# A change to a kernel

A Trainium2 kernel in Tile for eight cores. Each change is traced through the code before it is run; then its result is given, and at the end why.

## The inputs

From the reference program:

~~~python
kernel_name = 'mk_adaln_d1_jaxref_r4_6be65d'
~~~

The reference program's inputs, by name, type and shape, before any split over the cores:

~~~text
L0_attn_x: bfloat16 [2, 2048, 256]
L0_attn_Wq: bfloat16 [256, 256]
L0_attn_Wk: bfloat16 [256, 256]
L0_attn_Wv: bfloat16 [256, 256]
L0_attn_Wo: bfloat16 [256, 256]
L0_ffn_w1s: bfloat16 [256, 1024]
L0_ffn_w2s: bfloat16 [256, 1024]
L0_ffn_w3s: bfloat16 [1024, 256]
L0_ffn_W1: bfloat16 [8, 256, 1024]
L0_ffn_W2: bfloat16 [8, 256, 1024]
L0_ffn_W3: bfloat16 [8, 1024, 256]
L0_ffn_Wg: bfloat16 [256, 8]
L0_c: bfloat16 [2, 256]
L0_wmod: bfloat16 [256, 1536]
~~~

## The kernel

This version passes the check below.

~~~python
import numpy as np
import concourse.bass as bass
from concourse import mybir
from concourse.kernels.custom_comms.mesh import tile_mesh_allgather_device
F32 = mybir.dt.float32
F32R = mybir.dt.float32r
BF = mybir.dt.bfloat16
I32 = mybir.dt.int32
AF = mybir.ActivationFunctionType
OP = mybir.AluOpType
AX = mybir.AxisListType
PSUM = bass.MemoryType.PSUM
C = 112
NE = 8
WB = 6
SHIFT = 35.0
def input_shard_spec():
    return {"L0_c": ("core_a", None)}
def kernel(tc, ins, outs):
    nc = tc.nc
    V, A, G, T, SY = nc.vector, nc.scalar, nc.gpsimd, nc.tensor, nc.sync
    mm = T.matmul
    x_d = ins["L0_attn_x"][:, :, :].rearrange("b s d -> (b s) d")
    out_d = outs[0][:, :, :].rearrange("b s d -> (b s) d")
    pid = nc.partition_id()
    with (
        tc.tile_pool(name="const", bufs=1) as cp,
        tc.tile_pool(name="wts", bufs=1) as wp,
        tc.tile_pool(name="work", bufs=1) as kp,
        tc.tile_pool(name="ps", bufs=1, space=PSUM) as pp,
        tc.tile_pool(name="tmp", bufs=2) as at,
    ):
        def bank(i, shape, dtype=F32):
            return pp.tile(shape, dtype, name=f"b{i}", tag=f"b{i}", bufs=1)
        rot = {"m": 0, "s": 0}
        def mbank(shape, dtype=F32):
            rot["m"] += 1
            return bank(6 + rot["m"] % 2, shape, dtype)
        def sbank(shape, dtype=F32, n=5):
            rot["s"] += 1
            return bank(rot["s"] % n, shape, dtype)
        ak_cm = tc.tile_pool(name="akeep", bufs=1)
        ak = ak_cm.__enter__()
        xt = kp.tile([128, 5, 256], BF, name="xt")
        halo = ((pid * 4 + 31) % 32) * 128
        cT = cp.tile([128, 2], BF, name="cT")
        SY.dma_start(cT[:], ins["L0_c"][:, :].rearrange("o (k p) -> p (o k)", p=128))
        SY.dma_start(xt[:, 0, :], x_d[bass.ds(halo, 128), :])
        SY.dma_start(xt[:, 1:5, :], x_d[bass.ds(pid * 512, 512), :].rearrange("(n p) d -> p n d", p=128))
        wmod = ak.tile([128, 2, 1536], BF, name="wmod")
        wmod_d = ins["L0_wmod"][:, :].rearrange("(k p) d -> p k d", p=128)
        A.dma_start(wmod[:, :, 0:512], wmod_d[:, :, 0:512])
        wnat = {}
        for n in ("Wq", "Wk", "Wv"):
            wnat[n] = ak.tile([128, 2, 256], BF, name="nat" + n)
            (A if n != "Wv" else SY).dma_start(wnat[n][:], ins["L0_attn_" + n][:, :].rearrange("(k p) d -> p k d", p=128))
        flag_t = nc.inline_tensor(np.repeat(np.array([[0.0], [1], [1], [1], [0], [1], [1], [1]], np.float32), 128, 1))
        flag = cp.tile([128, 1], F32, name="flag")
        SY.dma_start(flag[:], flag_t[bass.ds(pid, 1), :].rearrange("a p -> p a"))
        wnat["Wo"] = ak.tile([128, 2, 256], BF, name="natWo")
        SY.dma_start(wnat["Wo"][:], ins["L0_attn_Wo"][:, :].rearrange("(k p) d -> p k d", p=128))
        SY.dma_start(wmod[:, :, 512:1536], wmod_d[:, :, 512:1536])
        wg = cp.tile([128, 2, 8], BF, name="wg")
        SY.dma_start(wg[:], ins["L0_ffn_Wg"][:, :].rearrange("(k p) e -> p k e", p=128))
        w1, w2, w3 = [], [], []
        def load_ffn(e):
            w1.append(wp.tile([128, 2, 1024], BF, name="w1", tag="w1", bufs=WB))
            w2.append(wp.tile([128, 2, 1024], BF, name="w2", tag="w2", bufs=WB))
            w3.append(wp.tile([128, 8, 256], BF, name="w3", tag="w3", bufs=WB))
            if e == 0:
                a, b, c = ins["L0_ffn_w1s"][:, :], ins["L0_ffn_w2s"][:, :], ins["L0_ffn_w3s"][:, :]
            else:
                a, b, c = (ins["L0_ffn_" + n][e - 1, :, :] for n in ("W1", "W2", "W3"))
            SY.dma_start(w1[e][:], a.rearrange("(k p) n -> p k n", p=128))
            SY.dma_start(w2[e][:], b.rearrange("(k p) n -> p k n", p=128))
            SY.dma_start(w3[e][:], c.rearrange("(k p) n -> p k n", p=128))
        ones = cp.tile([128, 128], F32, name="ones")
        V.memset(ones[:], 1.0)
        warm = cp.tile([128, 1], F32, name="warm")
        A.activation(warm[:], ones[:, 0:1], AF.Exp)
        identb = cp.tile([128, 128], BF, name="identb")
        G.affine_select(identb[:], ones[:], [[1, 128]], OP.is_equal, 0.0, base=0, channel_multiplier=-1)
        identf = cp.tile([128, 128], F32, name="identf")
        V.tensor_copy(identf[:], identb[:])
        pio = cp.tile([128, 2], I32, name="pio")
        G.iota(pio[:], [[0, 2]], base=0, channel_multiplier=1)
        V.tensor_scalar(pio[:], pio[:], 4, 1, OP.logical_shift_right, OP.bitwise_and)
        eo = cp.tile([128, 2], F32, name="eo")
        V.tensor_copy(eo[:, 1:2], pio[:, 1:2])
        V.tensor_scalar(eo[:, 0:1], pio[:, 0:1], -1.0, 1.0, OP.mult, OP.add)
        maskU = cp.tile([128, 2, 128], mybir.dt.int8, name="maskU")
        G.affine_select(maskU[:], ones[:].unsqueeze(1).to_broadcast([128, 2, 128]), [[0, 2], [-1, 128]], OP.is_gt, 0.0, base=0, channel_multiplier=1)
        nhalf = cp.tile([128, 5], F32, name="nhalf")
        G.memset(nhalf[:], -0.5)
        gbc = kp.tile([128, 2, 256], F32, name="gbc")
        mod8 = kp.tile([128, 8], F32, name="mod8")
        x2 = kp.tile([128, 4, 256], F32, name="x2")
        h2n = kp.tile([128, 4, 256], BF, name="h2n")
        h2Th = kp.tile([128, 2, 512], BF, name="h2Th")
        oh = kp.tile([128, 4, 8], BF, name="oh")
        S = kp.tile([128, 4, NE * C], BF, name="S")
        outt = kp.tile([128, 4, 256], BF, name="outt")
        slot = kp.tile([128, 4], F32, name="slot")
        posv = kp.tile([128, 4], F32, name="posv")
        rc = kp.tile([128, 4, 16], F32, name="rc")
        acts = kp.tile([128, 8, 512], BF, name="acts")
        V1 = ak.tile([128, 5, 16, 32], F32, name="V1")
        Dv = ak.tile([128, 4, 16, 32], F32, name="Dv")
        q_eo = ak.tile([128, 2, 4, 2, 128], F32, name="q_eo")
        kT = ak.tile([128, 2, 640], F32, name="kT")
        cf = cp.tile([128, 2], F32, name="cf")
        V.tensor_copy(cf[:], cT[:])
        ce = cp.tile([128, 2], F32, name="ce")
        A.activation(ce[:], cf[:], AF.Exp, scale=-1.0)
        V.tensor_scalar(ce[:], ce[:], 1.0, None, OP.add)
        sc = cp.tile([128, 2], F32, name="sc")
        V.reciprocal(ce[:], ce[:])
        V.tensor_tensor(sc[:], cf[:], ce[:], OP.mult)
        s3 = cp.tile([128, 2, 3], BF, name="s3")
        sr = cp.tile([128, 2], F32, name="sr")
        V.tensor_copy(s3[:, :, 0], sc[:])
        V.tensor_tensor(sr[:], sc[:], s3[:, :, 0], OP.subtract)
        V.tensor_copy(s3[:, :, 1], sr[:])
        V.tensor_tensor(sr[:], sr[:], s3[:, :, 1], OP.subtract)
        V.tensor_copy(s3[:, :, 2], sr[:])
        def mods(a0, ms):
            mps = mbank([128, 4, 3])
            for a, m in enumerate(ms):
                for fh in range(2):
                    for kh in range(2):
                        mm(mps[:, 2 * a + fh, :], wmod[:, kh, m * 256 + fh * 128 : m * 256 + fh * 128 + 128], s3[:, kh, :], start=kh == 0, stop=kh == 1)
            V.tensor_reduce(mod8[:, a0 : a0 + 4], mps[:], AX.X, OP.add)
            V.tensor_scalar(mod8[:, a0 + 2 : a0 + 4], mod8[:, a0 + 2 : a0 + 4], 1.0, None, OP.add)
        mods(0, (0, 1))
        SA, CA, SB, CB = (lambda k: mod8[:, 0 + k : 1 + k]), (lambda k: mod8[:, 2 + k : 3 + k]), (lambda k: mod8[:, 4 + k : 5 + k]), (lambda k: mod8[:, 6 + k : 7 + k])
        st = ak.tile([128, 5, 6], F32, name="st")
        mv = ak.tile([128, 5, 2], F32, name="mv")
        rs = ak.tile([128, 5], F32, name="rs")
        xn = ak.tile([128, 5, 256], F32, name="xn")
        def ln1(lo, hi):
            for i in range(lo, hi):
                V.bn_stats(st[:, i, :], xt[:, i, :])
                V.bn_aggr(mv[:, i, :], st[:, i, :])
            V.tensor_scalar(rs[:, lo:hi], mv[:, lo:hi, 1], 1e-5, None, OP.add)
            G.tensor_tensor(rs[:, lo:hi], rs[:, lo:hi], nhalf[:, lo:hi], OP.pow)
            for i in range(lo, hi):
                V.tensor_scalar(xn[:, i, :], xt[:, i, :], mv[:, i, 0:1], rs[:, i : i + 1], OP.subtract, OP.mult)
        WT = {}
        def wtrans(n):
            wps = mbank([128, 2, 256], BF)
            if n == "Wo":
                nat = ak.tile([128, 2, 256], BF, name="wop")
                for o2 in range(2):
                    for k in range(2):
                        ks = slice(k * 128, k * 128 + 128)
                        G.tensor_copy(nat[:, o2, ks].rearrange("p (r j d) -> p r j d", r=2, j=4), wnat[n][:, o2, ks].rearrange("p (j r d) -> p r j d", j=4, r=2))
            else:
                nat = wnat[n]
            for kh in range(2):
                for o2 in range(2):
                    src = nat[:, o2, kh * 128 : kh * 128 + 128]
                    T.transpose(wps[:, kh, o2 * 128 : o2 * 128 + 128], src, identb[:])
            WT[n] = kp.tile([128, 2, 256], BF, name="T" + n)
            A.copy(WT[n][:], wps[:])
        V.memset(V1[:, 1:5, :, 16:32], 1.0)
        def proj(lo, hi):
            n = (hi - lo) * 128
            hh = []
            for kh in range(2):
                hp = sbank([128, n])
                for i in range(lo, hi):
                    T.transpose(hp[:, (i - lo) * 128 : (i - lo) * 128 + 128], xn[:, i, kh * 128 : kh * 128 + 128], identf[:])
                hf = at.tile([128, n], F32, name="hf", tag="hf", bufs=4)
                hi_ = at.tile([128, n], BF, name="hi_", tag="hi_", bufs=4)
                lo_ = at.tile([128, n], BF, name="lo_", tag="lo_", bufs=4)
                A.activation(hf[:], hp[:], AF.Identity, bias=SA(kh), scale=CA(kh))
                A.copy(hi_[:], hf[:])
                V.tensor_tensor(lo_[:], hf[:], hi_[:], OP.subtract)
                hh += [(kh, hi_), (kh, lo_)]
            c0 = max(lo, 1)
            off = (c0 - lo) * 128
            for t in range(2):
                ps = sbank([128, n])
                for z, (kh, w) in enumerate(hh):
                    mm(ps[:], WT["Wk"][:, kh, t * 128 : t * 128 + 128], w[:], start=z == 0, stop=z == 3)
                A.copy(kT[:, t, lo * 128 : hi * 128], ps[:])
                ps = sbank([128, n - off])
                for z, (kh, w) in enumerate(hh):
                    mm(ps[:], WT["Wq"][:, kh, t * 128 : t * 128 + 128], w[:, off:n], start=z == 0, stop=z == 3)
                psv = ps[:].rearrange("p (c q) -> p c q", q=128)
                A.activation(q_eo[:, t, c0 - 1 : hi - 1, 0, :], psv, AF.Copy, scale=eo[:, 0:1])
                V.tensor_scalar(q_eo[:, t, c0 - 1 : hi - 1, 1, :], psv, eo[:, 1:2], None, OP.mult)
            for i in range(lo, hi):
                ps = sbank([128, 256])
                for z, (kh, w) in enumerate(hh):
                    mm(ps[:], w[:, (i - lo) * 128 : (i - lo) * 128 + 128], WT["Wv"][:, kh, :], start=z == 0, stop=z == 3)
                psv = ps[:].rearrange("p (h d) -> p h d", d=16)
                if i == 0:
                    V.tensor_scalar(V1[:, 0, :, 0:16], psv, flag[:, 0:1], None, OP.mult)
                    V.tensor_scalar(V1[:, 0, :, 16:32], ones[:, 0:16].unsqueeze(1).to_broadcast([128, 16, 16]), flag[:, 0:1], None, OP.mult)
                else:
                    A.copy(V1[:, i, :, 0:16], psv)
                    G.tensor_tensor(Dv[:, i - 1], V1[:, i], V1[:, i - 1], OP.subtract)
        OTs, P_ = {}, {}
        def scores(g):
            c, t = divmod(g, 2)
            Sb = [sbank([128, 2, 2, 128]) for _ in range(4)]
            for w in range(2):
                for j in range(4):
                    r = slice(32 * j, 32 * j + 32)
                    mm(Sb[j][:, w], kT[r, t, (c + w) * 128 : (c + w) * 128 + 128], q_eo[r, t, c], start=True, stop=True)
            P_[g] = []
            for jp in range(2):
                P = at.tile([128, 2, 2, 128], F32, name="P", tag="P", bufs=4)
                PL = at.tile([128, 2, 2, 128], F32, name="PL", tag="PL", bufs=4)
                for jj in range(2):
                    b = Sb[2 * jp + jj]
                    V.copy_predicated(b[:, 1], maskU[:], b[:, 0])
                    A.activation(P[:, jj], b[:, 1], AF.Exp, bias=-SHIFT, scale=0.25)
                G.affine_select(PL[:], P[:], [[0, 2], [0, 2], [1, 128]], OP.is_ge, 0.0, base=0, channel_multiplier=-1)
                P_[g].append((P, PL))
        def pv(g):
            c, t = divmod(g, 2)
            if t == 0:
                OTs[c] = bank(5, [128, 4, 128])
            OT = OTs[c]
            for par in range(2):
                for z in range(2):
                    for j in range(4):
                        h = 8 * t + 2 * j + par
                        P = P_[g][j // 2][z]
                        mm(OT[32 * j : 32 * j + 32, 2 * t + par, :], (V1, Dv)[z][:, c, h, :], P[:, j % 2, par, :], start=z == 0, stop=z == 1, tile_position=(0, 32 * j), skip_group_check=True)
        def post(c):
            OT = OTs[c]
            o32 = at.tile([128, 4, 128], F32, name="o32", tag="o32", bufs=2)
            A.copy(o32[:], OT[:])
            oT = mbank([128, 4, 4, 32])
            for u in range(4):
                T.transpose(oT[:, u], o32[:, u, :], identf[:])
            V.reciprocal(rc[:, c, :].rearrange("p (u j) -> p u j", u=4), oT[:, :, :, 16])
            on = at.tile([128, 16, 16], F32, name="on", tag="on", bufs=2)
            V.tensor_tensor(on[:], oT[:].rearrange("p u j d -> p (u j) d")[:, :, 0:16], rc[:, c, :].unsqueeze(2).to_broadcast([128, 16, 16]), OP.mult)
            oTT = mbank([128, 2, 128])
            for k in range(2):
                T.transpose(oTT[:, k, :], on[:].rearrange("p h d -> p (h d)")[:, k * 128 : k * 128 + 128], identf[:])
            onh = at.tile([128, 2, 128], BF, name="onh", tag="onh", bufs=2)
            onl = at.tile([128, 2, 128], BF, name="onl", tag="onl", bufs=2)
            A.copy(onh[:], oTT[:])
            V.tensor_tensor(onl[:], oTT[:], onh[:], OP.subtract)
            xp = mbank([128, 256])
            for z in range(4):
                mm(xp[:], (onh, onl)[z // 2][:, z % 2, :], WT["Wo"][:, z % 2, :], start=z == 0, stop=z == 3)
            xg = at.tile([128, 256], F32, name="xg", tag="xg", bufs=2)
            V.tensor_tensor(xg[:], xp[:], gbc[:, 0, :], OP.mult)
            V.tensor_tensor(x2[:, c, :], xg[:], xt[:, c + 1, :], OP.add)
            st2 = at.tile([128, 6], F32, name="st2", tag="st2", bufs=2)
            mv2 = at.tile([128, 2], F32, name="mv2", tag="mv2", bufs=2)
            r2 = at.tile([128, 1], F32, name="r2", tag="r2", bufs=2)
            V.bn_stats(st2[:], x2[:, c, :])
            V.bn_aggr(mv2[:], st2[:])
            V.tensor_scalar(r2[:], mv2[:, 1:2], 1e-5, None, OP.add)
            G.tensor_tensor(r2[:], r2[:], nhalf[:, 0:1], OP.pow)
            hn = at.tile([128, 256], F32, name="hn", tag="hn", bufs=2)
            V.tensor_scalar(hn[:], x2[:, c, :], mv2[:, 0:1], r2[:, 0:1], OP.subtract, OP.mult)
            G.tensor_copy(h2n[:, c, :], hn[:])
            tps = mbank([128, 2, 128])
            for kh in range(2):
                T.transpose(tps[:, kh, :], hn[:, kh * 128 : kh * 128 + 128], identf[:])
            hnT = at.tile([128, 2, 128], F32, name="hnT", tag="hnT", bufs=2)
            A.copy(hnT[:], tps[:])
            cs = slice(c * 128, c * 128 + 128)
            for kh in range(2):
                A.activation(h2Th[:, kh, cs], tps[:, kh, :], AF.Identity, bias=SB(kh), scale=CB(kh))
            lg = mbank([128, 8])
            for kh in range(2):
                mm(lg[:], hnT[:, kh, :], wgc[:, kh, :], start=kh == 0, stop=kh == 1)
            lgs = at.tile([128, 8], F32, name="lgs", tag="lgs", bufs=2)
            V.tensor_tensor(lgs[:], lg[:], lgb[:], OP.add)
            mx = at.tile([128, 8], F32, name="mx", tag="mx", bufs=2)
            mi = at.tile([128, 8], mybir.dt.uint32, name="mi", tag="mi", bufs=2)
            V.max(mx[:], lgs[:])
            V.max_index(mi[:], mx[:], lgs[:])
            mf = at.tile([128, 1], F32, name="mf", tag="mf", bufs=2)
            V.tensor_copy(mf[:], mi[:, 0:1])
            V.tensor_scalar(oh[:, c, :], iota8[:], mf[:, 0:1], None, OP.is_equal)
            pos = mbank([128, 8])
            for c2 in range(c + 1):
                mm(pos[:], Ub[:] if c2 == c else onesb[:], oh[:, c2, :], start=c2 == 0, stop=c2 == c)
            pj = at.tile([128, 8], F32, name="pj", tag="pj", bufs=2)
            V.scalar_tensor_tensor(pj[:], pos[:], 0.0, oh[:, c, :], OP.add, OP.mult, accum_out=posv[:, c : c + 1])
            V.scalar_tensor_tensor(slot[:, c : c + 1], mf[:], float(C), posv[:, c : c + 1], OP.mult, OP.add)
            V.tensor_scalar(S[:, c, :], iotar[:], slot[:, c : c + 1], None, OP.is_equal)
        ln1(0, 2)
        for n in ("Wk", "Wq", "Wv"):
            wtrans(n)
        proj(0, 2)
        scores(0)
        ln1(2, 5)
        proj(2, 4)
        pv(0)
        scores(1)
        wtrans("Wo")
        mods(4, (3, 4))
        gps = mbank([128, 2, 256])
        for a, m in enumerate((2, 5)):
            n = 0
            for kh in range(2):
                for i in range(3):
                    mm(gps[:, a, :], s3[:, kh, i : i + 1].to_broadcast([128, 128]), wmod[:, kh, m * 256 : m * 256 + 256], start=n == 0, stop=n == 5)
                    n += 1
        gm = ak.tile([128, 2, 256], F32, name="gm")
        A.activation(gm[:], gps[:], AF.Abs, scale=2.0)
        V.tensor_scalar(gbc[:], gps[:], 0.0, 0.5, OP.is_ge, OP.subtract)
        V.scalar_tensor_tensor(gbc[:], gm[:], 0.5, gbc[:], OP.max, OP.mult)
        wgf = cp.tile([128, 2, 8], F32, name="wgf")
        V.tensor_copy(wgf[:], wg[:])
        wgc = cp.tile([128, 2, 8], F32, name="wgc")
        lgb = cp.tile([128, 8], F32, name="lgb")
        lgp = mbank([128, 8])
        for kh in range(2):
            V.tensor_scalar(wgc[:, kh, :], wg[:, kh, :], CB(kh), None, OP.mult)
            mm(lgp[:], SB(kh).to_broadcast([128, 128]), wgf[:, kh, :], start=kh == 0, stop=kh == 1)
        V.tensor_copy(lgb[:], lgp[:])
        for e in range(9):
            load_ffn(e)
        Ub = cp.tile([128, 128], BF, name="Ub")
        G.affine_select(Ub[:], ones[:], [[1, 128]], OP.is_gt, 0.0, base=0, channel_multiplier=-1)
        onesb = cp.tile([128, 128], BF, name="onesb")
        G.memset(onesb[:], 1.0)
        iotar = cp.tile([128, NE * C], F32, name="iotar")
        G.iota(iotar[:], [[1, NE * C]], base=0, channel_multiplier=0, allow_small_or_imprecise_dtypes=True)
        iotap = cp.tile([128, NE], F32, name="iotap")
        G.iota(iotap[:], [[C, NE]], base=0, channel_multiplier=1, allow_small_or_imprecise_dtypes=True)
        iota8 = cp.tile([128, NE], F32, name="iota8")
        G.iota(iota8[:], [[1, NE]], base=0, channel_multiplier=0, allow_small_or_imprecise_dtypes=True)
        scores(2)
        pv(1)
        post(0)
        proj(4, 5)
        scores(3)
        pv(2)
        scores(4)
        pv(3)
        post(1)
        scores(5)
        pv(4)
        scores(6)
        pv(5)
        post(2)
        scores(7)
        pv(6)
        pv(7)
        post(3)
        def geglu(g_ps, u_ps, dst, shape):
            hg = at.tile(shape, BF, name="hg", tag="hg", bufs=3)
            A.activation(hg[:], g_ps, AF.Gelu)
            V.tensor_tensor(dst, hg[:], u_ps, OP.mult)
        for hf in range(2):
            cs = slice(256 * hf, 256 * hf + 256)
            for i in range(8):
                gu = sbank([128, 2, 256])
                for a, w in enumerate((w1, w2)):
                    for kh in range(2):
                        mm(gu[:, a, :], w[0][:, kh, i * 128 : i * 128 + 128], h2Th[:, kh, cs], start=kh == 0, stop=kh == 1)
                geglu(gu[:, 0, :], gu[:, 1, :], acts[:, i, cs], [128, 256])
        ak_cm.__exit__(None, None, None)
        with tc.tile_pool(name="ffn", bufs=1) as fk, tc.tile_pool(name="ffw", bufs=2) as fw:
            every = fk.tile([128, 8, 1024], BF, name="every")
            ST = fk.tile([128, NE, 512], BF, name="ST")
            xe = fk.tile([128, 2, NE, C], BF, name="xe")
            for hf in range(2):
                for kh in range(2):
                    gx = mbank([128, 4, C])
                    for c in range(4):
                        mm(gx[:], h2n[:, c, kh * 128 : kh * 128 + 128], S[:, c, hf * 4 * C : (hf + 1) * 4 * C], start=c == 0, stop=c == 3)
                    V.tensor_scalar(xe[:, kh, 4 * hf : 4 * hf + 4, :], gx[:], CB(kh), SB(kh), OP.mult, OP.add)
            acc = [bank(4 + i, [128, 2, 256]) for i in range(2)]
            for c in range(4):
                for i in range(8):
                    mm(acc[c // 2][:, c % 2, :], acts[:, i, c * 128 : c * 128 + 128], w3[0][:, i, :], start=(i == 0 and c % 2 == 0), stop=False, skip_group_check=True)
            sbc = mbank([128, 512])
            for c in range(4):
                mm(sbc[:, c * 128 : c * 128 + 128], slot[:, c : c + 1].to_broadcast([128, 128]), identf[:], start=True, stop=True)
            sbs = fk.tile([128, 512], F32, name="sbs")
            A.copy(sbs[:], sbc[:])
            acte = {}
            def gate_up(e):
                act = acte[e] = fw.tile([128, 8, C], BF, name="act", tag="act", bufs=2)
                for gi in range(2):
                    gp = sbank([128, 4, C], n=4)
                    up = sbank([128, 4, C], n=4)
                    for ps, w in ((gp, w1), (up, w2)):
                        for ii in range(4):
                            for kh in range(2):
                                i = 4 * gi + ii
                                mm(ps[:, ii, :], w[e + 1][:, kh, i * 128 : i * 128 + 128], xe[:, kh, e, :], start=kh == 0, stop=kh == 1)
                    geglu(gp[:], up[:], act[:, 4 * gi : 4 * gi + 4, :], [128, 4, C])
            def down(e):
                V.tensor_scalar(ST[:, e, :], sbs[:], iotap[:, e : e + 1], None, OP.is_equal)
                yp = mbank([C, 256])
                for i in range(8):
                    mm(yp[:], acte[e][:, i, :], w3[e + 1][:, i, :], start=i == 0, stop=i == 7)
                y = fw.tile([C, 256], BF, name="y", tag="y", bufs=2)
                A.copy(y[:], yp[:])
                for c in range(4):
                    mm(acc[c // 2][:, c % 2, :], ST[0:C, e, c * 128 : c * 128 + 128], y[:], start=False, stop=e == NE - 1, skip_group_check=True)
            gate_up(0)
            for e in range(1, NE):
                gate_up(e)
                down(e - 1)
            down(NE - 1)
            for c in range(4):
                t_ = fw.tile([128, 256], F32, name="t_", tag="t_", bufs=2)
                V.tensor_tensor(t_[:], acc[c // 2][:, c % 2, :], gbc[:, 1, :], OP.mult)
                V.tensor_tensor(outt[:, c, :], t_[:], x2[:, c, :], OP.add)
            tile_mesh_allgather_device(tc, every[:], outt[:].rearrange("p c d -> p (c d)"), "R p f -> S p R f", replica_groups=[list(range(8))])
            SY.dma_start(out_d.rearrange("(r c p) d -> p r c d", r=8, c=4), every[:].rearrange("p r (c d) -> p r c d", c=4))
~~~

## The check

Each version is built for the chip and then run in the instruction-level simulator with its race detector on. The run must end, and the outputs must be finite and agree with the reference within bounds. A version can fail by a data race, a semaphore race, a deadlock, NaN or inf, wrong values, a read of memory that it has not written, or a refusal by the build. The simulator fills memory that was never written with NaN and refuses most reads of bytes that still belong to an earlier tile. Tile gives a tile its slot at its first write; tiles of one tag take their slots in the order in which the code first writes them, while other ready work may be reordered; a deadlock over slots is found when the kernel is built.

## Change 1, to the kernel above

~~~diff
--- before.py
+++ after.py
@@ -13,6 +13,7 @@
 C = 112
 NE = 8
 WB = 6
+NWARM = 8
 SHIFT = 35.0
 def input_shard_spec():
     return {"L0_c": ("core_a", None)}
@@ -44,23 +45,24 @@
         xt = kp.tile([128, 5, 256], BF, name="xt")
         halo = ((pid * 4 + 31) % 32) * 128
         cT = cp.tile([128, 2], BF, name="cT")
-        SY.dma_start(cT[:], ins["L0_c"][:, :].rearrange("o (k p) -> p (o k)", p=128))
+        wmod = ak.tile([128, 2, 1536], BF, name="wmod")
+        wmod_d = ins["L0_wmod"][:, :].rearrange("(k p) d -> p k d", p=128)
+        flag = cp.tile([128, 1], F32, name="flag")
+        wg = cp.tile([128, 2, 8], BF, name="wg")
+        wnat = {n: ak.tile([128, 2, 256], BF, name="nat" + n) for n in ("Wq", "Wk", "Wv", "Wo")}
+        flag_t = nc.inline_tensor(np.repeat(np.array([[0.0], [1], [1], [1], [0], [1], [1], [1]], np.float32), 128, 1))
+        def load_w(eng, n):
+            eng.dma_start(wnat[n][:], ins["L0_attn_" + n][:, :].rearrange("(k p) d -> p k d", p=128))
+        A.dma_start(cT[:], ins["L0_c"][:, :].rearrange("o (k p) -> p (o k)", p=128))
+        A.dma_start(wmod[:, :, 0:512], wmod_d[:, :, 0:512])
         SY.dma_start(xt[:, 0, :], x_d[bass.ds(halo, 128), :])
         SY.dma_start(xt[:, 1:5, :], x_d[bass.ds(pid * 512, 512), :].rearrange("(n p) d -> p n d", p=128))
-        wmod = ak.tile([128, 2, 1536], BF, name="wmod")
-        wmod_d = ins["L0_wmod"][:, :].rearrange("(k p) d -> p k d", p=128)
-        A.dma_start(wmod[:, :, 0:512], wmod_d[:, :, 0:512])
-        wnat = {}
-        for n in ("Wq", "Wk", "Wv"):
-            wnat[n] = ak.tile([128, 2, 256], BF, name="nat" + n)
-            (A if n != "Wv" else SY).dma_start(wnat[n][:], ins["L0_attn_" + n][:, :].rearrange("(k p) d -> p k d", p=128))
-        flag_t = nc.inline_tensor(np.repeat(np.array([[0.0], [1], [1], [1], [0], [1], [1], [1]], np.float32), 128, 1))
-        flag = cp.tile([128, 1], F32, name="flag")
+        load_w(SY, "Wk")
+        load_w(SY, "Wq")
+        load_w(SY, "Wv")
         SY.dma_start(flag[:], flag_t[bass.ds(pid, 1), :].rearrange("a p -> p a"))
-        wnat["Wo"] = ak.tile([128, 2, 256], BF, name="natWo")
-        SY.dma_start(wnat["Wo"][:], ins["L0_attn_Wo"][:, :].rearrange("(k p) d -> p k d", p=128))
+        load_w(SY, "Wo")
         SY.dma_start(wmod[:, :, 512:1536], wmod_d[:, :, 512:1536])
-        wg = cp.tile([128, 2, 8], BF, name="wg")
         SY.dma_start(wg[:], ins["L0_ffn_Wg"][:, :].rearrange("(k p) e -> p k e", p=128))
         w1, w2, w3 = [], [], []
         def load_ffn(e):
@@ -74,24 +76,29 @@
             SY.dma_start(w1[e][:], a.rearrange("(k p) n -> p k n", p=128))
             SY.dma_start(w2[e][:], b.rearrange("(k p) n -> p k n", p=128))
             SY.dma_start(w3[e][:], c.rearrange("(k p) n -> p k n", p=128))
+        ET = mybir.EngineType
+        manual = tc.manual_schedule(engines={ET.PE, ET.Activation, ET.DVE, ET.Pool})
+        manual.__enter__()
         ones = cp.tile([128, 128], F32, name="ones")
         V.memset(ones[:], 1.0)
         warm = cp.tile([128, 1], F32, name="warm")
         A.activation(warm[:], ones[:, 0:1], AF.Exp)
+        wsrc = cp.tile([128, 512], BF, name="wsrc")
+        V.memset(wsrc[:], 0.0)
         identb = cp.tile([128, 128], BF, name="identb")
         G.affine_select(identb[:], ones[:], [[1, 128]], OP.is_equal, 0.0, base=0, channel_multiplier=-1)
         identf = cp.tile([128, 128], F32, name="identf")
-        V.tensor_copy(identf[:], identb[:])
+        G.affine_select(identf[:], ones[:], [[1, 128]], OP.is_equal, 0.0, base=0, channel_multiplier=-1)
         pio = cp.tile([128, 2], I32, name="pio")
         G.iota(pio[:], [[0, 2]], base=0, channel_multiplier=1)
         V.tensor_scalar(pio[:], pio[:], 4, 1, OP.logical_shift_right, OP.bitwise_and)
         eo = cp.tile([128, 2], F32, name="eo")
         V.tensor_copy(eo[:, 1:2], pio[:, 1:2])
         V.tensor_scalar(eo[:, 0:1], pio[:, 0:1], -1.0, 1.0, OP.mult, OP.add)
+        nhalf = cp.tile([128, 5], F32, name="nhalf")
+        G.memset(nhalf[:], -0.5)
         maskU = cp.tile([128, 2, 128], mybir.dt.int8, name="maskU")
         G.affine_select(maskU[:], ones[:].unsqueeze(1).to_broadcast([128, 2, 128]), [[0, 2], [-1, 128]], OP.is_gt, 0.0, base=0, channel_multiplier=1)
-        nhalf = cp.tile([128, 5], F32, name="nhalf")
-        G.memset(nhalf[:], -0.5)
         gbc = kp.tile([128, 2, 256], F32, name="gbc")
         mod8 = kp.tile([128, 8], F32, name="mod8")
         x2 = kp.tile([128, 4, 256], F32, name="x2")
@@ -108,6 +115,9 @@
         Dv = ak.tile([128, 4, 16, 32], F32, name="Dv")
         q_eo = ak.tile([128, 2, 4, 2, 128], F32, name="q_eo")
         kT = ak.tile([128, 2, 640], F32, name="kT")
+        wps = bank(4, [128, 512])
+        for _ in range(NWARM):
+            mm(wps[:], wsrc[:, 0:128], wsrc[:], start=True, stop=True)
         cf = cp.tile([128, 2], F32, name="cf")
         V.tensor_copy(cf[:], cT[:])
         ce = cp.tile([128, 2], F32, name="ce")
@@ -123,31 +133,29 @@
         V.tensor_copy(s3[:, :, 1], sr[:])
         V.tensor_tensor(sr[:], sr[:], s3[:, :, 1], OP.subtract)
         V.tensor_copy(s3[:, :, 2], sr[:])
-        def mods(a0, ms):
-            mps = mbank([128, 4, 3])
+        def mods(a0, ms, mps):
             for a, m in enumerate(ms):
                 for fh in range(2):
                     for kh in range(2):
                         mm(mps[:, 2 * a + fh, :], wmod[:, kh, m * 256 + fh * 128 : m * 256 + fh * 128 + 128], s3[:, kh, :], start=kh == 0, stop=kh == 1)
             V.tensor_reduce(mod8[:, a0 : a0 + 4], mps[:], AX.X, OP.add)
             V.tensor_scalar(mod8[:, a0 + 2 : a0 + 4], mod8[:, a0 + 2 : a0 + 4], 1.0, None, OP.add)
-        mods(0, (0, 1))
         SA, CA, SB, CB = (lambda k: mod8[:, 0 + k : 1 + k]), (lambda k: mod8[:, 2 + k : 3 + k]), (lambda k: mod8[:, 4 + k : 5 + k]), (lambda k: mod8[:, 6 + k : 7 + k])
         st = ak.tile([128, 5, 6], F32, name="st")
         mv = ak.tile([128, 5, 2], F32, name="mv")
         rs = ak.tile([128, 5], F32, name="rs")
         xn = ak.tile([128, 5, 256], F32, name="xn")
-        def ln1(lo, hi):
+        def ln1a(lo, hi):
             for i in range(lo, hi):
                 V.bn_stats(st[:, i, :], xt[:, i, :])
                 V.bn_aggr(mv[:, i, :], st[:, i, :])
             V.tensor_scalar(rs[:, lo:hi], mv[:, lo:hi, 1], 1e-5, None, OP.add)
             G.tensor_tensor(rs[:, lo:hi], rs[:, lo:hi], nhalf[:, lo:hi], OP.pow)
+        def ln1b(lo, hi):
             for i in range(lo, hi):
                 V.tensor_scalar(xn[:, i, :], xt[:, i, :], mv[:, i, 0:1], rs[:, i : i + 1], OP.subtract, OP.mult)
         WT = {}
-        def wtrans(n):
-            wps = mbank([128, 2, 256], BF)
+        def wtrans(n, wps, eng):
             if n == "Wo":
                 nat = ak.tile([128, 2, 256], BF, name="wop")
                 for o2 in range(2):
@@ -158,57 +166,57 @@
                 nat = wnat[n]
             for kh in range(2):
                 for o2 in range(2):
-                    src = nat[:, o2, kh * 128 : kh * 128 + 128]
-                    T.transpose(wps[:, kh, o2 * 128 : o2 * 128 + 128], src, identb[:])
+                    T.transpose(wps[:, kh, o2 * 128 : o2 * 128 + 128], nat[:, o2, kh * 128 : kh * 128 + 128], identb[:])
             WT[n] = kp.tile([128, 2, 256], BF, name="T" + n)
-            A.copy(WT[n][:], wps[:])
-        V.memset(V1[:, 1:5, :, 16:32], 1.0)
-        def proj(lo, hi):
+            (A.copy if eng is A else eng.tensor_copy)(WT[n][:], wps[:])
+        hl = {}
+        def hT(lo, hi, hps):
             n = (hi - lo) * 128
-            hh = []
+            hf = at.tile([128, 2, n], F32, name="hf", tag="hf", bufs=2)
+            hh = at.tile([128, 2, n], BF, name="hh", tag="hh", bufs=2)
+            hlo = at.tile([128, 2, n], BF, name="hlo", tag="hlo", bufs=2)
             for kh in range(2):
-                hp = sbank([128, n])
                 for i in range(lo, hi):
-                    T.transpose(hp[:, (i - lo) * 128 : (i - lo) * 128 + 128], xn[:, i, kh * 128 : kh * 128 + 128], identf[:])
-                hf = at.tile([128, n], F32, name="hf", tag="hf", bufs=4)
-                hi_ = at.tile([128, n], BF, name="hi_", tag="hi_", bufs=4)
-                lo_ = at.tile([128, n], BF, name="lo_", tag="lo_", bufs=4)
-                A.activation(hf[:], hp[:], AF.Identity, bias=SA(kh), scale=CA(kh))
-                A.copy(hi_[:], hf[:])
-                V.tensor_tensor(lo_[:], hf[:], hi_[:], OP.subtract)
-                hh += [(kh, hi_), (kh, lo_)]
+                    T.transpose(hps[kh][:, (i - lo) * 128 : (i - lo) * 128 + 128], xn[:, i, kh * 128 : kh * 128 + 128], identf[:])
+            A.activation(hf[:, 0], hps[0], AF.Identity, bias=SA(0), scale=CA(0))
+            V.tensor_scalar(hf[:, 1], hps[1], CA(1), SA(1), OP.mult, OP.add)
+            G.tensor_copy(hh[:, 0], hf[:, 0])
+            A.copy(hh[:, 1], hf[:, 1])
+            V.tensor_tensor(hlo[:, 0], hf[:, 0], hh[:, 0], OP.subtract)
+            V.tensor_tensor(hlo[:, 1], hf[:, 1], hh[:, 1], OP.subtract)
+            hl[lo] = [(0, hh[:, 0]), (1, hh[:, 1]), (0, hlo[:, 0]), (1, hlo[:, 1])]
+        def kq(lo, hi, t, ps):
+            n = (hi - lo) * 128
+            for a, nm in enumerate(("Wk", "Wq")):
+                for z, (kh, w) in enumerate(hl[lo]):
+                    mm(ps[:, a, :], WT[nm][:, kh, t * 128 : t * 128 + 128], w, start=z == 0, stop=z == 3)
             c0 = max(lo, 1)
-            off = (c0 - lo) * 128
-            for t in range(2):
-                ps = sbank([128, n])
-                for z, (kh, w) in enumerate(hh):
-                    mm(ps[:], WT["Wk"][:, kh, t * 128 : t * 128 + 128], w[:], start=z == 0, stop=z == 3)
-                A.copy(kT[:, t, lo * 128 : hi * 128], ps[:])
-                ps = sbank([128, n - off])
-                for z, (kh, w) in enumerate(hh):
-                    mm(ps[:], WT["Wq"][:, kh, t * 128 : t * 128 + 128], w[:, off:n], start=z == 0, stop=z == 3)
-                psv = ps[:].rearrange("p (c q) -> p c q", q=128)
-                A.activation(q_eo[:, t, c0 - 1 : hi - 1, 0, :], psv, AF.Copy, scale=eo[:, 0:1])
-                V.tensor_scalar(q_eo[:, t, c0 - 1 : hi - 1, 1, :], psv, eo[:, 1:2], None, OP.mult)
+            A.copy(kT[:, t, lo * 128 : hi * 128], ps[:, 0, :])
+            psv = ps[:, 1, (c0 - lo) * 128 :].rearrange("p (c q) -> p c q", q=128)
+            A.activation(q_eo[:, t, c0 - 1 : hi - 1, 0, :], psv, AF.Copy, scale=eo[:, 0:1])
+            V.tensor_scalar(q_eo[:, t, c0 - 1 : hi - 1, 1, :], psv, eo[:, 1:2], None, OP.mult)
+        def vproj(lo, hi, ps):
             for i in range(lo, hi):
-                ps = sbank([128, 256])
-                for z, (kh, w) in enumerate(hh):
-                    mm(ps[:], w[:, (i - lo) * 128 : (i - lo) * 128 + 128], WT["Wv"][:, kh, :], start=z == 0, stop=z == 3)
-                psv = ps[:].rearrange("p (h d) -> p h d", d=16)
+                for z, (kh, w) in enumerate(hl[lo]):
+                    mm(ps[:, i - lo, :], w[:, (i - lo) * 128 : (i - lo) * 128 + 128], WT["Wv"][:, kh, :], start=z == 0, stop=z == 3)
+            for i in range(lo, hi):
+                psv = ps[:, i - lo, :].rearrange("p (h d) -> p h d", d=16)
                 if i == 0:
-                    V.tensor_scalar(V1[:, 0, :, 0:16], psv, flag[:, 0:1], None, OP.mult)
-                    V.tensor_scalar(V1[:, 0, :, 16:32], ones[:, 0:16].unsqueeze(1).to_broadcast([128, 16, 16]), flag[:, 0:1], None, OP.mult)
+                    A.activation(V1[:, 0, :, 0:16], psv, AF.Copy, scale=flag[:, 0:1])
                 else:
                     A.copy(V1[:, i, :, 0:16], psv)
-                    G.tensor_tensor(Dv[:, i - 1], V1[:, i], V1[:, i - 1], OP.subtract)
-        OTs, P_ = {}, {}
+                    G.tensor_tensor(Dv[:, i - 1, :, 0:16], V1[:, i, :, 0:16], V1[:, i - 1, :, 0:16], OP.subtract)
+        OTs, P_, Sc, ch = {}, {}, {}, {}
+        order = (0, 1, 2, 3, 4)
         def scores(g):
             c, t = divmod(g, 2)
-            Sb = [sbank([128, 2, 2, 128]) for _ in range(4)]
+            Sb = Sc[g] = [bank(order[(4 * g + j) % 5], [128, 2, 2, 128]) for j in range(4)]
             for w in range(2):
                 for j in range(4):
                     r = slice(32 * j, 32 * j + 32)
                     mm(Sb[j][:, w], kT[r, t, (c + w) * 128 : (c + w) * 128 + 128], q_eo[r, t, c], start=True, stop=True)
+        def soft(g):
+            Sb = Sc.pop(g)
             P_[g] = []
             for jp in range(2):
                 P = at.tile([128, 2, 2, 128], F32, name="P", tag="P", bufs=4)
@@ -224,84 +232,168 @@
             if t == 0:
                 OTs[c] = bank(5, [128, 4, 128])
             OT = OTs[c]
-            for par in range(2):
-                for z in range(2):
+            for z in range(2):
+                for par in range(2):
                     for j in range(4):
                         h = 8 * t + 2 * j + par
                         P = P_[g][j // 2][z]
                         mm(OT[32 * j : 32 * j + 32, 2 * t + par, :], (V1, Dv)[z][:, c, h, :], P[:, j % 2, par, :], start=z == 0, stop=z == 1, tile_position=(0, 32 * j), skip_group_check=True)
-        def post(c):
-            OT = OTs[c]
-            o32 = at.tile([128, 4, 128], F32, name="o32", tag="o32", bufs=2)
-            A.copy(o32[:], OT[:])
-            oT = mbank([128, 4, 4, 32])
+        def stA1(c):
+            o32 = ch[c, "o32"] = at.tile([128, 4, 128], F32, name="o32", tag="o32", bufs=2)
+            A.copy(o32[:], OTs[c][:])
+        def stA2(c):
+            oT = ch[c, "oT"] = mbank([128, 4, 4, 32])
             for u in range(4):
-                T.transpose(oT[:, u], o32[:, u, :], identf[:])
+                T.transpose(oT[:, u], ch[c, "o32"][:, u, :], identf[:])
+        def stA3(c):
+            oT = ch[c, "oT"]
             V.reciprocal(rc[:, c, :].rearrange("p (u j) -> p u j", u=4), oT[:, :, :, 16])
-            on = at.tile([128, 16, 16], F32, name="on", tag="on", bufs=2)
+            on = ch[c, "on"] = at.tile([128, 16, 16], F32, name="on", tag="on", bufs=2)
             V.tensor_tensor(on[:], oT[:].rearrange("p u j d -> p (u j) d")[:, :, 0:16], rc[:, c, :].unsqueeze(2).to_broadcast([128, 16, 16]), OP.mult)
-            oTT = mbank([128, 2, 128])
+        def stA4(c):
+            oTT = ch[c, "oTT"] = mbank([128, 2, 128])
             for k in range(2):
-                T.transpose(oTT[:, k, :], on[:].rearrange("p h d -> p (h d)")[:, k * 128 : k * 128 + 128], identf[:])
+                T.transpose(oTT[:, k, :], ch[c, "on"][:].rearrange("p h d -> p (h d)")[:, k * 128 : k * 128 + 128], identf[:])
+        def stB1(c):
             onh = at.tile([128, 2, 128], BF, name="onh", tag="onh", bufs=2)
             onl = at.tile([128, 2, 128], BF, name="onl", tag="onl", bufs=2)
-            A.copy(onh[:], oTT[:])
-            V.tensor_tensor(onl[:], oTT[:], onh[:], OP.subtract)
-            xp = mbank([128, 256])
+            A.copy(onh[:], ch[c, "oTT"][:])
+            V.tensor_tensor(onl[:], ch[c, "oTT"][:], onh[:], OP.subtract)
+            ch[c, "ohl"] = (onh, onl)
+        def stB2(c):
+            xp = ch[c, "xp"] = mbank([128, 256])
             for z in range(4):
-                mm(xp[:], (onh, onl)[z // 2][:, z % 2, :], WT["Wo"][:, z % 2, :], start=z == 0, stop=z == 3)
+                mm(xp[:], ch[c, "ohl"][z // 2][:, z % 2, :], WT["Wo"][:, z % 2, :], start=z == 0, stop=z == 3)
+        def stB3(c):
             xg = at.tile([128, 256], F32, name="xg", tag="xg", bufs=2)
-            V.tensor_tensor(xg[:], xp[:], gbc[:, 0, :], OP.mult)
+            V.tensor_tensor(xg[:], ch[c, "xp"][:], gbc[:, 0, :], OP.mult)
             V.tensor_tensor(x2[:, c, :], xg[:], xt[:, c + 1, :], OP.add)
             st2 = at.tile([128, 6], F32, name="st2", tag="st2", bufs=2)
-            mv2 = at.tile([128, 2], F32, name="mv2", tag="mv2", bufs=2)
-            r2 = at.tile([128, 1], F32, name="r2", tag="r2", bufs=2)
+            mv2 = ch[c, "mv2"] = at.tile([128, 2], F32, name="mv2", tag="mv2", bufs=2)
+            r2 = ch[c, "r2"] = at.tile([128, 1], F32, name="r2", tag="r2", bufs=2)
             V.bn_stats(st2[:], x2[:, c, :])
             V.bn_aggr(mv2[:], st2[:])
             V.tensor_scalar(r2[:], mv2[:, 1:2], 1e-5, None, OP.add)
             G.tensor_tensor(r2[:], r2[:], nhalf[:, 0:1], OP.pow)
-            hn = at.tile([128, 256], F32, name="hn", tag="hn", bufs=2)
-            V.tensor_scalar(hn[:], x2[:, c, :], mv2[:, 0:1], r2[:, 0:1], OP.subtract, OP.mult)
+        def stC1(c):
+            hn = ch[c, "hn"] = at.tile([128, 256], F32, name="hn", tag="hn", bufs=2)
+            V.tensor_scalar(hn[:], x2[:, c, :], ch[c, "mv2"][:, 0:1], ch[c, "r2"][:, 0:1], OP.subtract, OP.mult)
             G.tensor_copy(h2n[:, c, :], hn[:])
-            tps = mbank([128, 2, 128])
+        def stC2(c):
+            tps = ch[c, "tps"] = mbank([128, 2, 128])
             for kh in range(2):
-                T.transpose(tps[:, kh, :], hn[:, kh * 128 : kh * 128 + 128], identf[:])
-            hnT = at.tile([128, 2, 128], F32, name="hnT", tag="hnT", bufs=2)
+                T.transpose(tps[:, kh, :], ch[c, "hn"][:, kh * 128 : kh * 128 + 128], identf[:])
+        def stC3(c):
+            hnT = ch[c, "hnT"] = at.tile([128, 2, 128], F32, name="hnT", tag="hnT", bufs=2)
+            tps = ch[c, "tps"]
             A.copy(hnT[:], tps[:])
             cs = slice(c * 128, c * 128 + 128)
             for kh in range(2):
                 A.activation(h2Th[:, kh, cs], tps[:, kh, :], AF.Identity, bias=SB(kh), scale=CB(kh))
-            lg = mbank([128, 8])
+        def stC4(c):
+            lg = ch[c, "lg"] = mbank([128, 8])
             for kh in range(2):
-                mm(lg[:], hnT[:, kh, :], wgc[:, kh, :], start=kh == 0, stop=kh == 1)
+                mm(lg[:], ch[c, "hnT"][:, kh, :], wgc[:, kh, :], start=kh == 0, stop=kh == 1)
+        def stD1(c):
             lgs = at.tile([128, 8], F32, name="lgs", tag="lgs", bufs=2)
-            V.tensor_tensor(lgs[:], lg[:], lgb[:], OP.add)
+            V.tensor_tensor(lgs[:], ch[c, "lg"][:], lgb[:], OP.add)
             mx = at.tile([128, 8], F32, name="mx", tag="mx", bufs=2)
             mi = at.tile([128, 8], mybir.dt.uint32, name="mi", tag="mi", bufs=2)
             V.max(mx[:], lgs[:])
             V.max_index(mi[:], mx[:], lgs[:])
-            mf = at.tile([128, 1], F32, name="mf", tag="mf", bufs=2)
+            mf = ch[c, "mf"] = at.tile([128, 1], F32, name="mf", tag="mf", bufs=2)
             V.tensor_copy(mf[:], mi[:, 0:1])
             V.tensor_scalar(oh[:, c, :], iota8[:], mf[:, 0:1], None, OP.is_equal)
-            pos = mbank([128, 8])
+        def stD2(c):
+            pos = ch[c, "pos"] = mbank([128, 8])
             for c2 in range(c + 1):
                 mm(pos[:], Ub[:] if c2 == c else onesb[:], oh[:, c2, :], start=c2 == 0, stop=c2 == c)
+        def stD3(c):
             pj = at.tile([128, 8], F32, name="pj", tag="pj", bufs=2)
-            V.scalar_tensor_tensor(pj[:], pos[:], 0.0, oh[:, c, :], OP.add, OP.mult, accum_out=posv[:, c : c + 1])
-            V.scalar_tensor_tensor(slot[:, c : c + 1], mf[:], float(C), posv[:, c : c + 1], OP.mult, OP.add)
+            V.scalar_tensor_tensor(pj[:], ch[c, "pos"][:], 0.0, oh[:, c, :], OP.add, OP.mult, accum_out=posv[:, c : c + 1])
+            V.scalar_tensor_tensor(slot[:, c : c + 1], ch[c, "mf"][:], float(C), posv[:, c : c + 1], OP.mult, OP.add)
+        def buildS(c):
             V.tensor_scalar(S[:, c, :], iotar[:], slot[:, c : c + 1], None, OP.is_equal)
-        ln1(0, 2)
-        for n in ("Wk", "Wq", "Wv"):
-            wtrans(n)
-        proj(0, 2)
+        def step(g, mid=lambda: None):
+            c, t = divmod(g, 2)
+            nxt = g + 1 < 8
+            if t == 0:
+                a, b = c - 1, c - 2
+                if a >= 0:
+                    stA1(a)
+                if nxt:
+                    scores(g + 1)
+                if b >= 0:
+                    stC1(b)
+                    stC2(b)
+                if a >= 0:
+                    stA2(a)
+                if nxt:
+                    soft(g + 1)
+                mid()
+                if a >= 0:
+                    stA3(a)
+                if b >= 0:
+                    stC3(b)
+                pv(g)
+                if a >= 0:
+                    stA4(a)
+                if b >= 0:
+                    stC4(b)
+            else:
+                a, b = c - 1, c - 2
+                if a >= 0:
+                    stB1(a)
+                if nxt:
+                    scores(g + 1)
+                if b >= 0:
+                    stD1(b)
+                if a >= 0:
+                    stB2(a)
+                if nxt:
+                    soft(g + 1)
+                mid()
+                if a >= 0:
+                    stB3(a)
+                pv(g)
+                if b >= 0:
+                    stD2(b)
+                    stD3(b)
+        ln1a(0, 2)
+        mods(0, (0, 1), bank(5, [128, 4, 3]))
+        ln1b(0, 2)
+        wtrans("Wk", bank(6, [128, 2, 256], BF), A)
+        wtrans("Wq", bank(7, [128, 2, 256], BF), A)
+        hT(0, 2, [bank(i, [128, 256])[:] for i in range(2)])
+        wtrans("Wv", bank(5, [128, 2, 256], BF), A)
+        kq(0, 2, 0, bank(4, [128, 2, 256]))
         scores(0)
-        ln1(2, 5)
-        proj(2, 4)
-        pv(0)
-        scores(1)
-        wtrans("Wo")
-        mods(4, (3, 4))
-        gps = mbank([128, 2, 256])
+        kq(0, 2, 1, bank(4, [128, 2, 256]))
+        soft(0)
+        V.memset(V1[:, 1:5, :, 16:32], 1.0)
+        V.tensor_scalar(V1[:, 0, :, 16:32], ones[:, 0:16].unsqueeze(1).to_broadcast([128, 16, 16]), flag[:, 0:1], None, OP.mult)
+        G.memset(Dv[:, 1:4, :, 16:32], 0.0)
+        G.tensor_tensor(Dv[:, 0, :, 16:32], V1[:, 1, :, 16:32], V1[:, 0, :, 16:32], OP.subtract)
+        vproj(0, 2, bank(6, [128, 2, 256]))
+        ln1a(2, 5)
+        ln1b(2, 4)
+        def hpB():
+            hp = bank(7, [128, 2, 256])
+            hT(2, 4, [hp[:, k] for k in range(2)])
+        step(0, hpB)
+        kq(2, 4, 0, bank(6, [128, 2, 256]))
+        kq(2, 4, 1, bank(7, [128, 2, 256]))
+        vproj(2, 4, bank(6, [128, 2, 256]))
+        step(1)
+        ln1b(4, 5)
+        hp = bank(7, [128, 2, 128])
+        hT(4, 5, [hp[:, k] for k in range(2)])
+        for t in range(2):
+            kq(4, 5, t, bank(6, [128, 2, 128]))
+        vproj(4, 5, bank(7, [128, 1, 256]))
+        wtrans("Wo", bank(7, [128, 2, 256], BF), A)
+        mods(4, (3, 4), bank(6, [128, 4, 3]))
+        gps = bank(7, [128, 2, 256])
         for a, m in enumerate((2, 5)):
             n = 0
             for kh in range(2):
@@ -316,7 +408,7 @@
         V.tensor_copy(wgf[:], wg[:])
         wgc = cp.tile([128, 2, 8], F32, name="wgc")
         lgb = cp.tile([128, 8], F32, name="lgb")
-        lgp = mbank([128, 8])
+        lgp = bank(6, [128, 8])
         for kh in range(2):
             V.tensor_scalar(wgc[:, kh, :], wg[:, kh, :], CB(kh), None, OP.mult)
             mm(lgp[:], SB(kh).to_broadcast([128, 128]), wgf[:, kh, :], start=kh == 0, stop=kh == 1)
@@ -333,36 +425,32 @@
         G.iota(iotap[:], [[C, NE]], base=0, channel_multiplier=1, allow_small_or_imprecise_dtypes=True)
         iota8 = cp.tile([128, NE], F32, name="iota8")
         G.iota(iota8[:], [[1, NE]], base=0, channel_multiplier=0, allow_small_or_imprecise_dtypes=True)
-        scores(2)
-        pv(1)
-        post(0)
-        proj(4, 5)
-        scores(3)
-        pv(2)
-        scores(4)
-        pv(3)
-        post(1)
-        scores(5)
-        pv(4)
-        scores(6)
-        pv(5)
-        post(2)
-        scores(7)
-        pv(6)
-        pv(7)
-        post(3)
+        step(2)
+        for g in range(3, 8):
+            step(g)
+        manual.__exit__(None, None, None)
+        for f in (stA1, stA2, stA3, stA4):
+            f(3)
+        for f in (stC1, stC2, stC3, stC4):
+            f(2)
+        for f in (stB1, stB2, stB3, stC1, stC2, stC3, stC4):
+            f(3)
+        for c in range(2, 4):
+            for f in (stD1, stD2, stD3):
+                f(c)
+        for c in range(4):
+            buildS(c)
         def geglu(g_ps, u_ps, dst, shape):
             hg = at.tile(shape, BF, name="hg", tag="hg", bufs=3)
             A.activation(hg[:], g_ps, AF.Gelu)
             V.tensor_tensor(dst, hg[:], u_ps, OP.mult)
-        for hf in range(2):
-            cs = slice(256 * hf, 256 * hf + 256)
+        for lo, hi in ((0, 256), (256, 512)):
             for i in range(8):
-                gu = sbank([128, 2, 256])
+                gu = sbank([128, 2, hi - lo], n=4)
                 for a, w in enumerate((w1, w2)):
                     for kh in range(2):
-                        mm(gu[:, a, :], w[0][:, kh, i * 128 : i * 128 + 128], h2Th[:, kh, cs], start=kh == 0, stop=kh == 1)
-                geglu(gu[:, 0, :], gu[:, 1, :], acts[:, i, cs], [128, 256])
+                        mm(gu[:, a, :], w[0][:, kh, i * 128 : i * 128 + 128], h2Th[:, kh, lo:hi], start=kh == 0, stop=kh == 1)
+                geglu(gu[:, 0, :], gu[:, 1, :], acts[:, i, lo:hi], [128, hi - lo])
         ak_cm.__exit__(None, None, None)
         with tc.tile_pool(name="ffn", bufs=1) as fk, tc.tile_pool(name="ffw", bufs=2) as fw:
             every = fk.tile([128, 8, 1024], BF, name="every")
~~~

### Trace

1. Hunks in order.
 - `NWARM = 8`; the loads of `cT` and `wmod[0:512]` move to the scalar queue, and `Wk`, `Wq`, `Wv`, `Wo` all go on sync.
 - `tc.manual_schedule` opens over PE, Activation, DVE and Pool. `wsrc` is added (1 KiB per partition), `identf` comes from `G.affine_select`, and eight warm matmuls go into bank 4.
 - `mods` and `wtrans` take a bank argument; `ln1` splits into `ln1a`/`ln1b`.
 - `proj` becomes `hT`/`kq`/`vproj` with tags `hf`, `hh`, `hlo`.
 - `Dv[..., 16:32]` is now written separately. `scores`/`soft` split over banks `(4g+j)%5`.
 - `pv` swaps its `par` and `z` loops.
 - `post` becomes stages `stA1`..`stD3` and `buildS`. The shared FFN uses `n=4`.

2. Loads and constants. Every tile keeps its loads under its name: `load_w` writes `wnat[n]`, and `flag`, `wg` and `xt` are loaded as before. `hf` holds 2×2×256×4 = 4096 bytes; the old tag held 4×256×4 = 4096. `hh` and `hlo` are 2048 each, like `hi_` and `lo_`. Growth is about 1 KiB, so no space sum is needed. `V.memset(wsrc[:], 0.0)` precedes the warm matmuls, whose `wps` is never read.

3. Prologue banks under a fixed engine order. Could a first write come before the last read of the previous tile in the same bank?
 - Bank 5: `mods`, then `Wv`, then OT of c=0. The reduce and `A.copy` precede each successor.
 - Banks 0 and 1: `hT` inputs are read by `A.activation(hf[:, 0]...` and the V op before `scores(0)` takes banks 0,1,2,3.
 - Bank 4: warm, `kq` t=0, `kq` t=1, then `scores(1)` on 4,0,1,2. `soft(0)` has finished with 0,1,2 in code order.
 - Bank 6: `Wk`, `vproj(0,2)`, `kq(2,4,0)`. Bank 7: `Wq`, `hpB`, `kq(2,4,1)`. Each has its readers before the next writer. Nothing is circular here.

4. `P`/`PL`, bufs=4. `soft(g+1)` takes two slots before `pv(g)` releases two, so at most four are live. For g=1, `soft(2)` reuses the slots of P_[0], which `pv(0)` read in `step(0)`. That closes the tag.

5. `mbank` counter in `step` (odd → 7, even → 6).
 - step 2: oT0 #1 (7), oTT0 #2 (6). step 3: xp0 #3 (7).
 - step 4: tps0 #4 (6) after `stB1(0)` read oTT0; oT1 #5 (7) after `stB3(0)`; oTT1 #6 (6) after `stC3(0)`; lg0 #7 (7) after `stA3(1)`.
 - step 5: xp1 #8 (6) after `stB1(1)`; pos0 #9 (7) after `stD1(0)`.
 - step 7 ends with xp2 #14 (6) and pos1 #15 (7), both read.
 Inside the manual region each successor follows the readers of its predecessor.

6. After `manual.__exit__`: oT3 #16 (6), oTT3 #17 (7), tps2 #18 (6), lg2 #19 (7). The code writes lg2 in `stC4(2)` before `stB1(3)` reads oTT3. Is this a slot cycle? The reads `A.copy(onh[:]...)` and the subtract need only oTT3 and free `onh`/`onl` slots, not lg2. Ordering is no longer manual, so they may run ahead. tps3 #21 (7) likewise needs `stD1(2)`, which depends on lg2 alone. There is no true cycle; a small deadlock risk remains.

7. Indices. `kq(2,4)` fills `q_eo` chunks 1 and 2; `kq(4,5)` fills chunk 3 and kT columns 512:640, ahead of `scores(6)`. `kq(0,2)` with `ps[:, 1, 128:]` fills chunk 0. `Dv[:, 1:4, :, 16:32]` is zero, which equals the difference of two blocks of ones; `Dv[:, 0, :, 16:32]` is `1 - flag`. V1 columns 16:32 are set before `pv(0)`. `wgc`, `lgb`, `Ub` and `iota8` are written before `step(2)`, while `stC4(0)` first runs in `step(4)`. Names and ranges agree.

8. `pv`, the swapped loops: `for z in range(2): for par in range(2): for j in range(4)` with `start=z == 0`. OT is `[128, 4, 128]` F32, 2048 bytes, exactly bank 5. Does swapping leave two accumulation groups open in one bank and quadrant? Take g=0, j=0, partitions 0-31:
 - z=0, par=0: start, writes columns 0:128 with V1·P and sets their bits.
 - z=0, par=1: start, writes columns 128:256 on the same partitions.
 - z=1, par=0: no start, Dv·PL onto columns 0:128.
 - z=1, par=1: no start, onto columns 128:256.
 The Trainium skill's PSUM page says that a starting matmul clears the bits of the whole 2 KiB bank on the quadrants it writes, and that a later non-starting matmul overwrites where the bit is clear. The second line thus clears the bits of columns 0:128, and the third overwrites instead of adding. Even heads lose V1·P; odd heads keep both terms. Quadrants j=1..3 repeat this.

9. Could the old loop have had the same defect? It ran z=0 then z=1 inside each `par`, so par=0 was complete before the start of par=1 cleared bits. Nor does `skip_group_check=True` change the bits. The kernel's own `acc` code starts only at `i == 0 and c % 2 == 0`, fitting a bank-wide clear. The hazard is new.

10. Resulting values. Row 32j+16 of OT is the softmax denominator, from V1/Dv column 16. For even heads it is now only Dv[..., 16]·PL. For c=1..3 that column is zero by `G.memset(Dv[:, 1:4, :, 16:32], 0.0)`; for c=0 it is `1 - flag`, zero on the six cores with flag 1. PL is finite, so the denominator is exactly 0. `V.reciprocal(rc[:, c, :]...` takes oT[..., 16] and gives inf. `on` becomes inf or NaN, and x2 and the output would carry NaN.

11. Remaining places. Other shared-bank groups (`kq` over `a`, `vproj` over i, `mods`, `gps`) finish one group before starting the next. `stD2` has one group. The `sbank(n=4)` banks avoid 4 and 5, which `acc` uses later.

12. Weighing. The lost partial sum in `pv` is certain on every schedule, because PE order is fixed there. The reordering need in step 6 is only a possible build-time stop. The zero denominators make the expected failure inf/NaN rather than finite wrong numbers, first met at `stA3(0)`. Forecast: the run reaches `V.reciprocal` on zeros and fails with non-finite values.

Verdict before the run: it produces NaN or inf (chance of passing: 5 in 100).

### Result

The version produced NaN or inf.

~~~text
concourse.bass_interp.WorkerFailure: Worker process crashed during simulation: 1 (exit code 1), 2 (exit code 1), 3 (exit code 1), 4 (exit code 1), 5 (exit code 1), 6 (exit code 1), 7 (exit code 1), 8 (exit code 1)
Worker 1 raised bass_rust.NonfiniteError: rc_172 has 16384 nonfinite elements, 50%
(The other workers' errors are in this exception's `raised`, and on stderr.)
~~~

## Trying a fix

Steps 8 and 10 found this fault. `rc_172` is the tile `rc` that `V.reciprocal` fills. It has 128×4×16 = 8192 values, 32768 bytes over its partitions, so 16384 as 50% fits a count of bytes or of repeated views, which is likely only. Half of each row is the even heads. The `par` loop must enclose `z` again.

~~~diff
--- before.py
+++ after.py
@@ -233,6 +233,6 @@
                 OTs[c] = bank(5, [128, 4, 128])
             OT = OTs[c]
-            for z in range(2):
-                for par in range(2):
+            for par in range(2):
+                for z in range(2):
                     for j in range(4):
                         h = 8 * t + 2 * j + par
~~~

With `par` outermost, each head's V1 and Dv products meet before the next start clears the bank's bits in that quadrant, so the denominators are positive again. The matmul count and space stay the same. What remains is a possible fault that the early stop hid; the order of the `mbank` tiles after `manual.__exit__`, where `stC4(2)` precedes `stB1(3)`, is not one, since the build already got past its deadlock search. A race elsewhere is less likely. Chance of passing: 88 in 100.

The patched version passed the check.

The run confirms the loop order as the fault; no chip ran the patched version. It is a cure, and gives up only the swap, V1 products of both parities before those with Dv. "must enclose" is too strong: a start at `par == 0` and `z == 0` alone is untried. "a count of bytes" misreads 16384: `rc[:, c, :]` broadcast to `[128, 16, 16]` has 32768 elements, half of them even heads. No printed place needs the same mend.

## Why change 1 failed

The rule that decides the case is that a start matmul clears the written-bits of its whole bank in the quadrants it writes, though not the data, so an unfinished group there is overwritten by its next matmul. The Trainium skill's PSUM page states it; the code alone does not. Before the change, `z` inside `par` finished each group first.

On a chip the harm is real: the page records the overwrite as measured on trn2, with no error raised.

The trace in hindsight. The forecast was right. Steps 8 and 10 decided it: the bits of the four (z, par) pairs, then the zero denominator.

Two false steps. Step 1 has the load of `wmod[0:512]` move to the scalar queue, but `A.dma_start(wmod[:, :, 0:512]` stood there before; of the two loads it names, `cT` alone moves, and nothing turns on this. Step 12: "first met at `stA3(0)`" holds only on the six cores with flag 1. On the two with flag 0, Dv column 16 for c=0 is 1 and the kept keys give a positive sum, so the first zero denominator comes at `stA3(1)`.

Step 6's "a small deadlock risk remains" is settled: the failing version got as far as simulation, and the patched version keeps that order and passed.

To carry over. When loops over start and accumulate matmuls are interchanged, list the open groups per PSUM bank and 32-partition quadrant: a start between another group's first and later matmul makes the later one overwrite, even in disjoint columns.
